# A change to a kernel

A Trainium2 kernel in raw Bass. Each change is traced through the code before it is run; then its result is given, and at the end why.

## The inputs

From the reference program:

~~~python
kernel_name = 'mk_adaln_ffn_d2_seqx_r8_b1fe20'
~~~

The reference program's inputs, by name, type and shape:

~~~text
x: float32 [8, 128, 512]
itok_B_3_7: int32 [8]
itok_B_1_7: int32 [8]
L0_cond_weight: float32 [8, 512, 512]
L0_ffn_weight: float32 [512, 512]
L0_ffn_bias: float32 [512]
L0_ffn_lora_A: float32 [3, 16, 512]
L0_ffn_lora_B: float32 [3, 512, 16]
L0_ffn_lora_start_indices: int32 [4]
L1_cond_weight: float32 [512, 512]
L1_cond_bias: float32 [512]
L1_cond_lora_a_weights: float32 [8, 16, 512]
L1_cond_lora_b_weights: float32 [8, 512, 16]
L1_cond_scaling_factors: float32 [8]
L1_ffn_W: float32 [512, 512]
L1_ffn_b: float32 [512]
L1_ffn_A: float32 [512, 32]
L1_ffn_Bmat: float32 [32, 512]
L1_ffn_LiMEs: float32 [8, 32]
~~~

## The kernel

This version passes the check below. Parts that the changes do not touch are left out, as marked.

~~~python
from contextlib import ExitStack
import concourse.bass as bass
from concourse import mybir
F32 = mybir.dt.float32
F32R = mybir.dt.float32r
I32 = mybir.dt.int32
ALU = mybir.AluOpType
ACT = mybir.ActivationFunctionType
AX = mybir.AxisListType
P = 128
EPS = 1e-6
GAMMA = 0.5
SOFT_TOPK_TEMP = 0.5
ALPHA = 16.0
NB, S, D = 8, 128, 512
C = D // P
NP = NB // 2
NL0, NL1, RANK = 3, 8, 16
K1 = NB * RANK
R, NE = 32, 8
NS = R + 2 * NE
SCALING = ALPHA / R
IDS = NB + 1 + NL0 + 1
EARLY = {"small": C * NS, "b1c": C, "b2c": C, "b3": 1, "ids": IDS}
AL = {"a_t": C * P, "l_t": NE}
LATE = {"bias": D, "bm": D, "lr": R}
G = 4
K2 = 2 * RANK
REST = slice(4 * RANK, 6 * RANK)
def width(pack):
    return sum(pack.values())
def place(pack, name):
    at = 0
    for n, w in pack.items():
        if n == name:
            return slice(at, at + w)
        at += w
def build(nc, x, W0, W1, W23, g0, g1, scale, early, al, late, b0_rows, be_rows, out):
    ctx = ExitStack()
    with ctx:
        def sb(name, shape, dt=F32):
            return ctx.enter_context(nc.sbuf_tensor(name, shape, dt))
        def sem(name):
            return ctx.enter_context(nc.semaphore(name))
        RING = 3
        w_in = sb("w_in", [P, RING, C * D])
        w_hi = sb("w_hi", [P, 2, C, D], F32R)
        w_lo = sb("w_lo", [P, 2, C, D], F32R)
        w1_hi = sb("w1_hi", [P, C, D], F32R)
        w1_lo = sb("w1_lo", [P, C, D], F32R)
# ... lines 51 to 62 left out
        b0 = sb("b0", [P, NP, D], F32R)
        be = sb("be", [P, NP, D + NS], F32R)
# ... lines 65 to 101 left out
        rows1 = x_in[:, NP - 1].rearrange("p c s -> p (c s)")
        rows0 = x_in[:, NP - 2].rearrange("p c s -> p (c s)")
        ae_rows = c0_row[0:2 * NS, 1]
        def flat(ap):
            return ap.rearrange("p c s -> p (c s)")
        b1_hi = flat(c0_hi[:, 1, 0:2]).rearrange("p (c k) -> p c k", k=K1)
        b1_lo = flat(c0_hi[:, 1, 2:4]).rearrange("p (c k) -> p c k", k=K1)
        b0_parts = flat(c0_lo[:, 1]).rearrange("p (t d) -> p t d", t=2)
# ... lines 110 to 121 left out
        lg, lgd, mx, sub, ex, prob, gate, wgt, tot = (
            free[1][:, NB * (P + place(spots, n).start):NB * (P + place(spots, n).stop)]
            .rearrange("p (b e) -> p b e", b=4 if n == "tot" else NB) for n in spots)
        zp_hi = flat(c0_hi[:, 1, 0:1]).rearrange("p (b r) -> p b r", b=NB)
        z_parts = c0_hi[:, 0].rearrange("p c s -> p (c s)").rearrange("p (b s) -> p b s", b=NB)
        out_sb = free[2].rearrange("p (n d) -> p n d", d=D)
        bank = [ctx.enter_context(nc.psum_tensor(f"bank{n}", [P, D], F32)) for n in range(8)]
        w23_landed = [sem(f"w23_landed{c}") for c in range(C)]
        w2_0_landed = sem("w2_0_landed")
        w_landed = [[sem(f"w_landed{b}_{h}") for h in range(2)] for b in range(NB)]
        w1_landed = [sem(f"w1_landed{h}") for h in range(2)]
        x_landed = [sem(f"x_landed{i}") for i in range(NP)]
        early_landed, al_landed = sem("early_landed"), sem("al_landed")
        g0_landed, g1_landed, s_landed = sem("g0_landed"), sem("g1_landed"), sem("s_landed")
        b0_stored, be_stored, w3_landed = sem("b0_stored"), sem("be_stored"), sem("w3_landed")
        b0_landed, be_landed = sem("b0_landed"), sem("be_landed")
        late_landed = sem("late_landed")
        out_stored = [sem(f"out_stored{n}") for n in range(4)]
        ident_zero, ident_done, iota_done = sem("ident_zero"), sem("ident_done"), sem("iota_done")
        warm_done, ones_r_done = sem("warm_done"), sem("ones_r_done")
        rows_step, rows_done = sem("rows_step"), sem("rows_done")
        bw_step, bw_hi_done, bw_lo_done = sem("bw_step"), sem("bw_hi_done"), sem("bw_lo_done")
        ones_done, ldiag_step = sem("ones_done"), sem("ldiag_step")
        ident_r_done, bm_hi_done, bm_done = sem("ident_r_done"), sem("bm_hi_done"), sem("bm_done")
        id_step, adapters_done, block_done = sem("id_step"), sem("adapters_done"), sem("block_done")
        a0_ready, a0_hi_done, a0_done = sem("a0_ready"), sem("a0_hi_done"), sem("a0_done")
        b0_hi_done, b0_done = sem("b0_hi_done"), sem("b0_done")
        a1_ready, a1_hi_done, a1_done = sem("a1_ready"), sem("a1_hi_done"), sem("a1_done")
        b1_ready, b1_hi_done, b1_lo_done = sem("b1_ready"), sem("b1_hi_done"), sem("b1_lo_done")
        b2_hi_done, b2_lo_done = sem("b2_hi_done"), sem("b2_lo_done")
        w2_hi0_done, w2_hi_done, w2_lo_done = sem("w2_hi0_done"), sem("w2_hi_done"), sem("w2_lo_done")
# ... lines 153 to 178 left out
        out_ready, out_done = sem("out_ready"), sem("out_done")
        def chunk(ap, c):
            return ap[:, P * c:P * (c + 1)]
        def tok(ap, b):
            return ap[..., S * (b % 2):S * (b % 2 + 1)]
        def columns(step):
            return slice(0, D) if step < NB - 1 else slice(D // 2 * (step - NB + 1), D // 2 * (step - NB + 2))
        def f32(ap):
            return ap.bitcast(F32)
        def w23_in(c, which):
            at = 2 * D * (c % 2) + D * which
            return w_in[:, c // 2, at:at + D]
        order = [0, 1, 2, "w1"] + list(range(3, NB))
        def w_slot(b):
            n = order.index(b)
            return (n + 2) % RING
        def raw(b, h):
            half = C * D // 2
            return w_in[:, w_slot(b), half * h:half * (h + 1)].rearrange("p (c d) -> p c d", d=D)
        def part(ap, h):
            return ap[:, 2 * h:2 * h + 2]
        w3_slot, W3_AFTER = (len(order) + 2) % RING, order[len(order) - 3]
        w3_again = w_in[:, w3_slot].rearrange("p (c d) -> p c d", d=D)
        def pairs(ap):
            return ap.rearrange("p (n k) -> p n k", k=K2)
        engines = ctx.enter_context(nc.Block())
        @engines.sync
        def _(sp):
            def load_x(i):
                sp.dma_start(flat(x_in[:, i]), x[i]).then_inc(x_landed[i], 16)
            def load_w23(c):
                at = 2 * D * (c % 2)
                sp.dma_start(w_in[:, c // 2, at:at + 2 * D], W23[c]).then_inc(w23_landed[c], 16)
            sp.dma_start(w_in[:, 0, D:2 * D], W23[0][:, D:2 * D]).then_inc(w23_landed[0], 16)
            load_w23(1)
            load_w23(2)
# ... lines 215 to 217 left out
            slot, half = w_slot("w1"), C * D // 2
            sp.wait_ge(w_landed[2][1], 16)
            sp.wait_ge(w_hi_done, 2)
            sp.wait_ge(w_lo_done, 2)
            for h in range(2):
                sp.dma_start(w_in[:, slot, half * h:half * (h + 1)],
                             W1[:, half * h:half * (h + 1)]).then_inc(w1_landed[h], 16)
            def spread(parts, rows, stored):
                src = f32(parts[:, 0]).unsqueeze(1).to_broadcast([P, G - 1, parts.shape[-1]])
                sp.dma_start(rows[0:G - 1].rearrange("g p d -> p g d"), src).then_inc(stored, 16)
                sp.dma_start(rows[G - 1], f32(parts[:, 1])).then_inc(stored, 16)
            def gathered(rows):
                return rows.rearrange("g (k i) d -> (g k) (i d)", i=NP)
            sp.wait_ge(b0_hi_done, 1)
            sp.wait_ge(b0_done, 1)
            spread(b0_parts, b0_rows, b0_stored)
            sp.wait_ge(b0_stored, 32)
            sp.dma_start(f32(flat(b0[:])), gathered(b0_rows)).then_inc(b0_landed, 16)
            sp.wait_ge(a0_ready, 1)
            sp.wait_ge(w_landed[3][1], 16)
            load_x(2)
            sp.wait_ge(a1_ready, 1)
            load_x(3)
            sp.wait_ge(be_hi_done, 1)
            sp.wait_ge(be_done, 1)
            sp.wait_ge(bes_hi_done, 1)
            sp.wait_ge(bes_done, 1)
            spread(be_parts, be_rows, be_stored)
            sp.wait_ge(be_stored, 32)
            sp.dma_start(f32(flat(be[:])), gathered(be_rows)).then_inc(be_landed, 16)
            sp.wait_ge(al_ready, 1)
            sp.dma_start(late_t[:], late).then_inc(late_landed, 16)
            sp.wait_ge(w_hi_done, 2 * W3_AFTER + 2)
            sp.wait_ge(w_lo_done, 2 * W3_AFTER + 2)
            sp.dma_start(w3_again, W23.rearrange("c p n -> p c n")[:, :, D:]).then_inc(w3_landed, 16)
            for step in range(NB + 1):
                b, at = min(step, NB - 1), columns(step)
                sp.wait_ge(out_done, step + 1)
                sp.dma_start(out[b][:, at], out_sb[:, b % 4, at]).then_inc(out_stored[b % 4], 16)
            for n in range(4):
                sp.wait_ge(out_stored[n], 32 if n < 3 else 48)
        @engines.gpsimd
        def _(pool):
            def load_w(b):
                slot = w_slot(b)
                n = order.index(b)
                if n == 1:
                    pool.wait_ge(w2_lo_done, 2)
                    pool.wait_ge(w3_lo_done, 2)
                elif n == 2:
                    pool.wait_ge(w2_lo_done, 4)
                    pool.wait_ge(w3_lo_done, 4)
                elif n >= 3 and order[n - 3] == "w1":
                    pool.wait_ge(w1_hi_done, 2)
                    pool.wait_ge(w1_lo_done, 2)
                elif n >= 3:
                    pool.wait_ge(w_hi_done, 2 * order[n - 3] + 2)
                    pool.wait_ge(w_lo_done, 2 * order[n - 3] + 2)
                half = C * D // 2
                for h in range(2):
                    row = bass.IndirectOffsetOnAxis(ap=rows_i[:, h, b:b + 1], axis=0)
                    nc.gpsimd.indirect_dma_start(w_in[:, slot, half * h:half * (h + 1)], None, W0,
                                                 row).then_inc(w_landed[b][h], 16)
            nc.gpsimd.iota(rows_i[:], [[1, 2], [0, NB]], base=0, channel_multiplier=2)
            nc.gpsimd.iota(part_i[:], [[0, 5]], base=0, channel_multiplier=1).then_inc(iota_done, 1)
            nc.gpsimd.memset(ident[:], 0.0).then_inc(ident_zero, 1)
            pool.wait_ge(ident_zero, 1)
            nc.gpsimd.affine_select(out=ident[:], in_=ident[:], compare_op=ALU.not_equal, fill=1.0, base=0,
                                    pattern=[[-1, P]], channel_multiplier=1).then_inc(ident_done, 1)
            nc.gpsimd.memset(ones_f[:], 1.0).then_inc(ones_done, 1)
            pool.wait_ge(rows_done, 1)
            load_w(0)
            pool.wait_ge(adapters_done, 1)
            row1 = bass.IndirectOffsetOnAxis(ap=adapter_i[:, 1:2], axis=0)
            nc.gpsimd.indirect_dma_start(rows1, None, g1, row1).then_inc(g1_landed, 16)
            load_w(1)
            pool.wait_ge(adapters_done, 2)
            row0 = bass.IndirectOffsetOnAxis(ap=adapter_i[:, 0:1], axis=0)
            nc.gpsimd.indirect_dma_start(rows0, None, g0, row0).then_inc(g0_landed, 16)
            nc.gpsimd.indirect_dma_start(s_c[:], None, scale, row1).then_inc(s_landed, 16)
            load_w(2)
            pool.wait_ge(b0_stored, 32)
            for b in range(3, NB):
                load_w(b)
            pool.wait_ge(late_landed, 16)
            nc.gpsimd.affine_select(out=l_diag[:], in_=l_rep.unsqueeze(1).to_broadcast([NB * NE, NB, R]),
                                    compare_op=ALU.is_ge, fill=0.0, base=0, pattern=[[-NE, NB], [0, R]],
                                    channel_multiplier=1).then_inc(ldiag_step, 1)
            pool.wait_ge(ldiag_step, 1)
            nc.gpsimd.affine_select(out=l_diag[:], in_=l_diag[:], compare_op=ALU.is_ge, fill=0.0,
                                    base=NE - 1, pattern=[[NE, NB], [0, R]],
                                    channel_multiplier=-1).then_inc(ldiag_step, 1)
        @engines.scalar
        def _(act):
            def x_high(i):
                act.wait_ge(x_landed[i], 16)
                nc.scalar.copy(x_hi[:, i], x_in[:, i]).then_inc(x_hi_done, 1)
            def w_high(b, half=range(2)):
                for h in half:
                    if b >= 2 and h == 0:
                        act.wait_ge(c0_ready, b - 1)
                    elif b == 1 and h == 0:
                        act.wait_ge(ae_ready, 1)
                    act.wait_ge(w_landed[b][h], 16)
                    nc.scalar.copy(part(w_hi[:, b % 2], h), raw(b, h)).then_inc(w_hi_done, 1)
            def w1_high(half):
                act.wait_ge(be_ready, 1)
                for h in half:
                    act.wait_ge(w1_landed[h], 16)
                    nc.scalar.copy(part(w1_hi[:], h), raw("w1", h)).then_inc(w1_hi_done, 1)
            def m_high(m):
                act.wait_ge(m_ready, m + 1)
                nc.scalar.copy(m_hi[:, m], bank[m][:]).then_inc(m_hi_done, 1)
            def low0_high(i):
                act.wait_ge(block_done, 1)
                act.wait_ge(low0_ready, i + 1)
                if i >= 1:
                    act.wait_ge(y_ready, 2 * i)
                for j in range(2):
                    at = slice(S * j, S * (j + 1))
                    last = nc.scalar.activation(low0[:, at], bank[6][:, at], ACT.Copy, scale=block[:, j:j + 1])
                last.then_inc(low0_hi_done, 1)
            def low1_high(i):
                act.wait_ge(low1_ready, i + 1)
                if i == 0:
                    act.wait_ge(be_stored, 32)
                for j in range(2):
                    last = nc.scalar.activation(low1[:, 2 * i + j], bank[7][:, S * j:S * (j + 1)], ACT.Copy,
                                                scale=block[:, j:j + 1])
                last.then_inc(low1_hi_done, 1)
            def adapters_high(t, ps):
                return nc.scalar.copy(t[:, :, 1:], pairs(ps).unsqueeze(2).to_broadcast([P, C * NP, G - 1, K2]))
            def save_c0(b):
                if b == 1:
                    act.wait_ge(aet_ready, 1)
                if b >= 2:
                    act.wait_ge(c0t_ready, b - 1)
                act.wait_ge(c0_ready, b + 1)
                nc.scalar.copy(c0_row[:, b % 2], bank[b % 2][:]).then_inc(c0_saved, 1)
            def c0_high(b):
                if b >= 4:
                    act.wait_ge(y_ready, 2 * (b // 2 - 1))
                act.wait_ge(c0t_ready, b + 1)
                nc.scalar.copy(tok(c0_hi[:, (b // 2) % 2], b),
                               bank[2 + b % 2][:].rearrange("p (c s) -> p c s", s=S)).then_inc(c0t_hi_done, 1)
            def x1_high(i, h):
                act.wait_ge(x1_summed, 2 * i + h + 1)
                nc.scalar.copy(part(x_hi[:, i], h), part(x_in[:, i], h)).then_inc(x1_hi_done, 1)
            act.dma_start(w_in[:, 0, 0:D], W23[0][:, 0:D]).then_inc(w2_0_landed, 16)
            act.dma_start(early_t[:], early).then_inc(early_landed, 16)
            act.dma_start(late_t[0:R, 0:width(AL)], al).then_inc(al_landed, 16)
            for c in range(C):
                act.wait_ge(w23_landed[c], 16)
# ... lines 371 to 384 left out
            for m in range(C):
                m_high(m)
            act.wait_ge(b1_ready, 1)
            nc.scalar.copy(flat(b1_hi), bank[7][:]).then_inc(b1_hi_done, 1)
            act.wait_ge(g0_landed, 16)
            nc.scalar.copy(b0_parts[:, 0], rows0[:, D:2 * D]).then_inc(b0_hi_done, 1)
            act.wait_ge(ae_ready, 1)
            nc.scalar.copy(ae_rows, bank[5][0:2 * NS, :]).then_inc(ae_saved, 1)
# ... lines 393 to 396 left out
            act.wait_ge(s_landed, 16)
            nc.scalar.activation(be_parts[:, 0, 0:D], bank[4][:], ACT.Copy, scale=s_c[:]).then_inc(be_hi_done, 1)
            save_c0(1)
            c0_high(0)
            act.wait_ge(a0_ready, 1)
            adapters_high(a0, bank[6][:]).then_inc(a0_hi_done, 1)
            w1_high((0,))
# ... lines 404 to 406 left out
            act.wait_ge(smalls_ready, 1)
            nc.scalar.activation(bes_f[:], bank[7][:, 0:NS], ACT.Copy, scale=s_c[:]).then_inc(bes_saved, 1)
            low0_high(0)
            w_high(3)
            act.wait_ge(a1_ready, 1)
            adapters_high(a1, bank[5][:]).then_inc(a1_hi_done, 1)
            x_high(2)
# ... lines 414 to 450 left out
            act.wait_ge(gate_in, 1)
            nc.scalar.activation(gate[:], gate[:], ACT.Exp, scale=-1.0 / SOFT_TOPK_TEMP).then_inc(gate_exp, 1)
            act.wait_ge(zp_hi_done, 1)
            hi2 = f32(zp_hi[:]).unsqueeze(2).to_broadcast([P, NB, 2, R])
# ... lines 455 to 460 left out
        def _(dve):
            def x_low(i):
                dve.wait_ge(x_hi_done, i + 1)
                nc.vector.tensor_tensor(x_lo[:, i], x_in[:, i], f32(x_hi[:, i]), ALU.subtract).then_inc(x_lo_done, 1)
            def w_low(b, half=range(2)):
                for h in half:
                    if b >= 2 and h == 0:
                        dve.wait_ge(c0_ready, b - 1)
                    elif b == 1 and h == 0:
                        dve.wait_ge(ae_ready, 1)
                    dve.wait_ge(w_hi_done, 2 * b + h + 1)
                    nc.vector.tensor_tensor(part(w_lo[:, b % 2], h), raw(b, h), f32(part(w_hi[:, b % 2], h)),
                                            ALU.subtract).then_inc(w_lo_done, 1)
            def c0_low(b):
                if b >= 4:
                    dve.wait_ge(y_ready, 2 * (b // 2 - 1))
                dve.wait_ge(c0t_hi_done, b + 1)
                nc.vector.tensor_tensor(tok(c0_lo[:, (b // 2) % 2], b),
                                        bank[2 + b % 2][:].rearrange("p (c s) -> p c s", s=S),
                                        f32(tok(c0_hi[:, (b // 2) % 2], b)), ALU.subtract).then_inc(c0t_lo_done, 1)
            def low0_low(i):
                if i >= 1:
                    dve.wait_ge(y_ready, 2 * i)
                dve.wait_ge(low0_hi_done, i + 1)
                for j in range(2):
                    at = slice(S * j, S * (j + 1))
                    last = nc.vector.scalar_tensor_tensor(low0[REST, at], bank[6][REST, at],
                                                          block[REST, j:j + 1], f32(low0[REST, at]),
                                                          ALU.mult, ALU.subtract)
                last.then_inc(low0_lo_done, 1)
            def low1_low(i):
                dve.wait_ge(low1_hi_done, i + 1)
                for j in range(2):
                    b = 2 * i + j
                    last = nc.vector.scalar_tensor_tensor(low1[REST, b], bank[7][REST, S * j:S * (j + 1)],
                                                          block[REST, j:j + 1], f32(low1[REST, b]),
                                                          ALU.mult, ALU.subtract)
                last.then_inc(low1_lo_done, 1)
            def small_saved(i):
                dve.wait_ge(zt_ready, i + 1)
                nc.vector.tensor_scalar(z_t[:, 2 * S * i:2 * S * (i + 1)],
                                        bank[ZT_BANK[i]][0:2 * NS, 0:2 * S],
                                        bias_small[:, 0:1], None, ALU.add).then_inc(zt_saved, 1)
            def m_low(m):
                dve.wait_ge(m_hi_done, m + 1)
                nc.vector.tensor_tensor(m_lo[:, m], bank[m][:], f32(m_hi[:, m]),
                                        ALU.subtract).then_inc(m_lo_done, 1)
            def x1_low(i, h):
                dve.wait_ge(x1_hi_done, 2 * i + h + 1)
                nc.vector.tensor_tensor(part(x_lo[:, i], h), part(x_in[:, i], h), f32(part(x_hi[:, i], h)),
                                        ALU.subtract).then_inc(x1_lo_done, 1)
            def x1_sum(i, h):
                dve.wait_ge(y_ready, 2 * i + h + 1)
                for m in (2 * h, 2 * h + 1):
                    y = bank[4 + h][:, 2 * S * (m % 2):2 * S * (m % 2 + 1)]
                    last = nc.vector.scalar_tensor_tensor(x_in[:, i, m], y, bias1_c[:, m:m + 1], x_in[:, i, m],
                                                          ALU.add, ALU.add)
                last.then_inc(x1_summed, 1)
            steps = [0]
            def step(ins):
                steps[0] += 1
                ins.then_inc(id_step, 1)
            def w0_rows():
                dve.wait_ge(iota_done, 1)
                dve.wait_ge(early_landed, 16)
                id0_i = ids_i[:, 0:NB].unsqueeze(1).to_broadcast([P, 2, NB])
                nc.vector.scalar_tensor_tensor(rows_i[:], id0_i, float(2 * P), rows_i[:], ALU.mult,
                                               ALU.add).then_inc(rows_done, 1)
            def adapter_rows():
                def bits(at, shift, mask):
                    step(nc.vector.tensor_scalar(part_i[:, at:at + 1], part_i[:, 0:1], shift, mask,
                                                 ALU.logical_shift_right, ALU.bitwise_and))
                bits(1, 0, NP - 1)
                bits(2, 2, RANK - 1)
                bits(3, 6, 1)
                bits(4, 4, 1)
                step(nc.vector.tensor_copy(ids_f[:], ids_i[:, NB:]))
                dve.wait_ge(id_step, steps[0])
                step(nc.vector.tensor_copy(part_f[:], part_i[:]))
                dve.wait_ge(id_step, steps[0])
                pair, rank, second, stacked = (part_f[:, n:n + 1] for n in (1, 2, 3, 4))
                step(nc.vector.scalar_tensor_tensor(count[:, 0:1], pair, 2.0, second, ALU.mult, ALU.add))
                step(nc.vector.tensor_scalar(block[:, 0:1], stacked, 0.0, None, ALU.is_equal))
                nc.vector.tensor_scalar(block[:, 1:2], stacked, 1.0, None, ALU.is_equal).then_inc(block_done, 1)
                nc.vector.scalar_tensor_tensor(adapter_i[:, 1:2], ids_f[:, 0:1], float(RANK), rank,
                                               ALU.mult, ALU.add).then_inc(adapters_done, 1)
                dve.wait_ge(id_step, steps[0])
                step(nc.vector.tensor_scalar(started[:], ids_f[:, 1:], count[:, 0:1], None, ALU.is_le))
                dve.wait_ge(id_step, steps[0])
                step(nc.vector.tensor_reduce(count[:, 1:2], started[:], AX.X, ALU.add))
                dve.wait_ge(id_step, steps[0])
                step(nc.vector.tensor_scalar(count[:, 2:3], count[:, 1:2], -1.0, 0.0, ALU.add, ALU.max))
                dve.wait_ge(id_step, steps[0])
                nc.vector.scalar_tensor_tensor(adapter_i[:, 0:1], count[:, 2:3], float(RANK), rank,
                                               ALU.mult, ALU.add).then_inc(adapters_done, 1)
                dve.wait_ge(block_done, 1)
            nc.vector.memset(warm[:], 0.0).then_inc(warm_done, 1)
            for c in range(C):
# ... lines 559 to 562 left out
                nc.vector.tensor_tensor(w1_lo[:, c], w23_in(c, 1), f32(w1_hi[:, c]),
                                        ALU.subtract).then_inc(w3_lo_done, 1)
                dve.wait_ge(w2_hi_done if c else w2_hi0_done, c or 1)
                nc.vector.tensor_tensor(w_lo[:, 1, c], w23_in(c, 0), f32(w_hi[:, 1, c]),
                                        ALU.subtract).then_inc(w2_lo_done, 1)
# ... lines 568 to 584 left out
            dve.wait_ge(b1_hi_done, 1)
            nc.vector.tensor_tensor(flat(b1_lo), bank[7][:], f32(flat(b1_hi)), ALU.subtract).then_inc(b1_lo_done, 1)
            dve.wait_ge(b0_hi_done, 1)
            nc.vector.tensor_tensor(b0_parts[:, 1], rows0[:, D:2 * D], f32(b0_parts[:, 0]),
# ... lines 589 to 657 left out
            low1_low(NP - 2)
            dve.wait_ge(w3_landed, 16)
            dve.wait_ge(c0t_ready, NB - 1)
            dve.wait_ge(late_landed, 16)
# ... lines 662 to 668 left out
            def small_sum(h):
                dve.wait_ge(zr_ready, h + 1)
                ps = bank[ZR_BANK[h]][:, 0:4 * 2 * NS].rearrange("p (b n) -> p b n", n=2 * NS)
                nc.vector.tensor_copy(zr[:, 4 * h:4 * h + 4], ps[:, :, 0:NS]).then_inc(zr_step, 1)
                dve.wait_ge(zr_step, h + 1)
                nc.vector.tensor_tensor(zr[:, 4 * h:4 * h + 4], ps[:, :, NS:2 * NS], zr[:, 4 * h:4 * h + 4],
                                        ALU.add).then_inc(zr_done, 1)
# ... lines 676 to 685 left out
            nc.vector.tensor_reduce(top[:], zr[:, :, R:NS].rearrange("p b (g e) -> p g b e", g=2), AX.XY, ALU.max,
                                    apply_absolute_value=True).then_inc(top_done, 1)
            dve.wait_ge(topt_ready, 1)
            nc.vector.tensor_reduce(r2[:, 0:1], bank[4][0:2, 0:S].rearrange("p (n two) -> p n two", two=2)[:, :, 1],
                                    AX.X, ALU.max).then_inc(r_step, 1)
            dve.wait_ge(r_step, 1)
            nc.vector.tensor_scalar(r2[:, 1:2], r2[:, 0:1], EPS, None, ALU.max).then_inc(r_step, 1)
            dve.wait_ge(r_step, 2)
            nc.vector.reciprocal(r2[:, 0:1], r2[:, 1:2]).then_inc(r_step, 1)
# ... lines 695 to 698 left out
            dve.wait_ge(lg_step, 1)
            nc.vector.tensor_scalar(lgd[:], zr[:, :, R + NE:NS], r_b[:, 1:2], None, ALU.mult).then_inc(lg_step, 1)
            dve.wait_ge(lg_step, 2)
            nc.vector.scalar_tensor_tensor(lg[:], zr[:, :, R:R + NE], r_b[:, 0:1], lgd[:], ALU.mult,
                                           ALU.add).then_inc(lg_step, 1)
            dve.wait_ge(lg_step, 3)
            for b in range(NB):
                last = nc.vector.max(mx[:, b], lg[:, b])
            last.then_inc(lg_step, 1)
            dve.wait_ge(lg_step, 4)
            nc.vector.tensor_tensor(sub[:, :, 0:NE], lg[:], mx[:, :, 0:1].to_broadcast([P, NB, NE]), ALU.subtract)
# ... lines 710 to 721 left out
            dve.wait_ge(gate_exp, 1)
            nc.vector.tensor_scalar(gate[:], gate[:], 1.0, None, ALU.add).then_inc(prob_step, 1)
            dve.wait_ge(prob_step, 4)
            nc.vector.reciprocal(gate[:], gate[:]).then_inc(prob_step, 1)
# ... lines 726 to 729 left out
            dve.wait_ge(prob_step, 7)
            nc.vector.tensor_scalar(tot[:, 3], tot[:, 2], 1e-9, None, ALU.add).then_inc(prob_step, 1)
            dve.wait_ge(prob_step, 8)
            nc.vector.reciprocal(tot[:, 0], tot[:, 3]).then_inc(prob_step, 1)
# ... lines 734 to 758 left out
        def _(pe):
            mm = nc.tensor.matmul
            def product(o, parts, start=True, stop=True):
                for n, (st, mv) in enumerate(parts):
                    ins = mm(o, st, mv, start=start and n == 0, stop=stop and n == len(parts) - 1)
                return ins
            def three(hi, lo, mhi, mlo):
                return [(hi, mhi), (hi, mlo), (lo, mhi)]
            def wide(o, at, parts):
                for n, (st, mv) in enumerate(parts):
                    ins = mm(o[:, at:at + mv.shape[-1]], st, mv, start=n == 0, stop=n == len(parts) - 1)
                return ins
            def layer_a(b):
                i = b // 2
                if b >= 2:
                    pe.wait_ge(c0_saved, b - 1)
                else:
                    pe.wait_ge(m_lo_done, b + 1)
                pe.wait_ge(x_hi_done, i + 1)
                pe.wait_ge(x_lo_done, i + 1)
                for h in range(2):
                    pe.wait_ge(w_hi_done, 2 * b + h + 1)
                    pe.wait_ge(w_lo_done, 2 * b + h + 1)
                    parts = []
                    for c in (2 * h, 2 * h + 1):
                        parts += three(tok(x_hi[:, i, c], b), tok(x_lo[:, i, c], b), w_hi[:, b % 2, c], w_lo[:, b % 2, c])
                    last = product(bank[b % 2][:], parts, start=h == 0, stop=h == 1)
                last.then_inc(c0_ready, 1)
            def turn_c0(b):
                pe.wait_ge(c0_saved, b + 1)
                if b >= 2:
                    pe.wait_ge(c0t_lo_done, b - 1)
                elif b == 1:
                    pe.wait_ge(m_lo_done, C)
                else:
                    pe.wait_ge(ae_summed, 1)
                for c in range(C):
                    last = nc.tensor.transpose(bank[2 + b % 2][:, S * c:S * (c + 1)], chunk(c0_row[:, b % 2], c),
                                               ident[:])
                last.then_inc(c0t_ready, 1)
            def low_rank(o, adapters, i, hi, lo):
                parts = []
                for c in range(C):
                    st = adapters[:, NP * c + i].rearrange("p g k -> p (g k)")
                    parts += [(st, hi[:, c]), (st, lo[:, c])]
                return product(o, parts)
            def layer_low0(i):
                pe.wait_ge(c0t_lo_done, 2 * i + 2)
                if i >= 1:
                    pe.wait_ge(low0_lo_done, i)
                else:
                    pe.wait_ge(a0_hi_done, 1)
                    pe.wait_ge(a0_done, 1)
                low_rank(bank[6][:, 0:2 * S], a0, i, c0_hi[:, i % 2], c0_lo[:, i % 2]).then_inc(low0_ready, 1)
            def layer_b(i, h):
                if i >= 1:
                    pe.wait_ge(x1_summed, 2 * (i - 1) + h + 1)
                elif h == 0:
                    pe.wait_ge(w1_hi_done, 2)
                    pe.wait_ge(w1_lo_done, 2)
                    pe.wait_ge(be_hi_done, 1)
                    pe.wait_ge(be_done, 1)
                    pe.wait_ge(b0_landed, 16)
                else:
                    pe.wait_ge(a1_hi_done, 1)
                    pe.wait_ge(a1_done, 1)
                for m in (2 * h, 2 * h + 1):
                    o = bank[4 + h][:, 2 * S * (m % 2):2 * S * (m % 2 + 1)]
                    parts = []
                    for c in range(C):
                        parts += three(chunk(w1_hi[:, c], m), chunk(w1_lo[:, c], m),
                                       c0_hi[:, i % 2, c], c0_lo[:, i % 2, c])
                    product(o, parts, stop=False)
                    pe.wait_ge(low0_lo_done, i + 1)
                    last = product(o, [(chunk(b0[:, i], m), low0[:])], start=False)
                last.then_inc(y_ready, 1)
            def layer_low1(i):
                pe.wait_ge(x1_lo_done, 2 * i + 2)
                if i >= 1:
                    pe.wait_ge(low1_lo_done, i)
                else:
                    pe.wait_ge(a1_done, 1)
                    pe.wait_ge(bes_summed, 1)
                    pe.wait_ge(bsm_step, 1)
                low_rank(bank[7][:, 0:2 * S], a1, i, x_hi[:, i], x_lo[:, i]).then_inc(low1_ready, 1)
            def turn_rows(o, rows, by_pair):
                for c in range(C):
                    to = chunk(o[:], c)
                    last = nc.tensor.transpose(to.rearrange("p (i k) -> p k i", k=K2) if by_pair else to, chunk(rows, c),
                                               ident[:])
                return last
            def m_chunk(c):
                pe.wait_ge(w2_hi_done if c else w2_hi0_done, c or 1)
                pe.wait_ge(w3_hi_done, c + 1)
                for m in range(C):
                    mm(bank[m][:], chunk(w_hi[:, 1, c], m), w1_hi[:, c], start=c == 0, stop=False)
                pe.wait_ge(w3_lo_done, c + 1)
                for m in range(C):
                    mm(bank[m][:], chunk(w_hi[:, 1, c], m), w1_lo[:, c], start=False, stop=False)
                pe.wait_ge(w2_lo_done, c + 1)
                for m in range(C):
                    mm(bank[m][:], chunk(w_lo[:, 1, c], m), w1_hi[:, c], start=False, stop=False)
            pe.wait_ge(warm_done, 1)
            for _ in range(9):
                mm(bank[5][:], warm[:], warm[:].unsqueeze(1).to_broadcast([P, C, P]), start=True, stop=True)
            for c in range(C - 1):
                m_chunk(c)
            pe.wait_ge(al_landed, 16)
            for c in range(C):
                last = mm(bank[4][:, NE * c:NE * (c + 1)], a_t[:, c], l_t, start=True, stop=True)
            last.then_inc(al_ready, 1)
            m_chunk(C - 1)
            pe.wait_ge(ident_r_done, 1)
            for m in range(C):
                mm(chunk(bank[m][:], m), ident_r[:], ident_r[:], start=False, stop=True).then_inc(m_ready, 1)
            pe.wait_ge(small_lo_done, 1)
            parts = []
            for c in range(C):
                parts += [(small_parts[:, c], w_hi[:, 1, c]), (small_parts[:, c], w_lo[:, 1, c])]
            product(bank[5][0:2 * NS, :], parts).then_inc(ae_ready, 1)
            pe.wait_ge(g1_landed, 16)
            pe.wait_ge(ident_done, 1)
            turn_rows(bank[7], rows1[:, D:2 * D], False).then_inc(b1_ready, 1)
            layer_a(0)
            pe.wait_ge(b1_hi_done, 1)
            pe.wait_ge(b1_lo_done, 1)
            parts = []
            for c in range(C):
                parts += three(b1_hi[:, c], b1_lo[:, c], w1_hi[:, c], w1_lo[:, c])
            pe.wait_ge(small_done, 1)
            product(bank[4][:], parts).then_inc(be_ready, 1)
            pe.wait_ge(ae_saved, 1)
            pe.wait_ge(m_lo_done, 3)
            for c in range(C):
                last = nc.tensor.transpose(bank[2][:, 2 * NS * c:2 * NS * (c + 1)], chunk(ae_rows, c),
                                           ident[0:2 * NS, 0:2 * NS])
            last.then_inc(aet_ready, 1)
            pe.wait_ge(g0_landed, 16)
            turn_rows(bank[6], rows0[:, 0:D], True).then_inc(a0_ready, 1)
            layer_a(1)
            turn_c0(0)
            for i in range(1, NP):
                layer_a(2 * i)
                if i == 1:
                    turn_c0(1)
                    pe.wait_ge(b2_lo_done, 1)
                    parts = []
                    for c in range(C):
                        parts += [(b1_hi[:, c], small_parts[:, c]), (b1_lo[:, c], small_parts[:, c, 0:NS])]
                    wide(bank[7], 0, parts)
                    product(bank[7][0:2 * NS, 2 * NS:2 * NS + 2],
                            [(small_parts[:, c], b2_parts[:, c]) for c in range(C)]).then_inc(smalls_ready, 1)
                    turn_rows(bank[5], rows1[:, 0:D], True).then_inc(a1_ready, 1)
                layer_low0(i - 1)
                if i >= 2:
                    layer_low1(i - 2)
                layer_b(i - 1, 0)
                turn_c0(2 * i)
                layer_a(2 * i + 1)
                layer_b(i - 1, 1)
                turn_c0(2 * i + 1)
            def small_outputs(i):
                parts = []
                for c in range(C):
                    parts += [(ae[:, c], x_hi[:, i, c]), (ae[:, c], x_lo[:, i, c])]
                o = bank[ZT_BANK[i]][:, 0:2 * S]
                product(o[0:2 * NS], parts[:-1], stop=False)
                pe.wait_ge(low1_lo_done, i + 1)
                mm(o[0:NS], be[:, i, D:], low1[:, 2 * i:2 * i + 2].rearrange("p b s -> p (b s)"), start=False, stop=False)
                product(o[0:2 * NS], parts[-1:], start=False).then_inc(zt_ready, 1)
            def turn_small(i):
                pe.wait_ge(zt_saved, i + 1)
                for b in (2 * i, 2 * i + 1):
                    at = 2 * NS * (b % 4)
                    last = nc.tensor.transpose(bank[ZR_BANK[b // 4]][:, at:at + 2 * NS], z_t[:, S * b:S * (b + 1)],
                                               ident[0:2 * NS, 0:2 * NS])
                if i % 2 == 1:
                    last.then_inc(zr_ready, 1)
            def second_layer(b, chunks=range(C), step=None):
                i = b // 2
                o, at = OUT_BANK[b if step is None else step], columns(b if step is None else step)
                parts = []
                for c in chunks:
                    parts += three(tok(x_hi[:, i, c], b), tok(x_lo[:, i, c], b), m_hi[:, c, at], m_lo[:, c, at])
                if C - 1 in chunks:
                    parts += [(low1[:, b], be[:, i, at])]
                product(bank[o][:, at], parts, start=0 in chunks, stop=False)
            def routed(b, step=None):
                o, at = OUT_BANK[b if step is None else step], columns(b if step is None else step)
                product(bank[o][:, at], [(z_parts[:, b], bm_parts[:, at])], start=False).then_inc(out_ready, 1)
            pe.wait_ge(ae_hi_done, 1)
            pe.wait_ge(ae_done, 1)
            pe.wait_ge(be_landed, 16)
            pe.wait_ge(c0_saved, NB)
            small_outputs(0)
            small_outputs(1)
            layer_low0(NP - 1)
            layer_low1(NP - 2)
            layer_b(NP - 1, 0)
            layer_b(NP - 1, 1)
            pe.wait_ge(x1_summed, 2 * NP - 1)
            small_outputs(2)
            pe.wait_ge(low0_lo_done, NP)
            turn_small(0)
            turn_small(1)
# ... lines 964 to 978 left out
            pe.wait_ge(top_done, 1)
            nc.tensor.transpose(bank[4][0:2, 0:S], top[:], ident[:]).then_inc(topt_ready, 1)
            second_layer(1, range(3, C))
            pe.wait_ge(r_done, 1)
            pe.wait_ge(ones_done, 1)
            mm(bank[4][:, S:S + 2], ones_f[0:2], r2d[:], start=True, stop=True).then_inc(rb_ready, 1)
            second_layer(2)
            second_layer(3)
# ... lines 987 to 993 left out
            mm(bank[4][:, 256:256 + NB * R], w_tok, l_diag[:].rearrange("k b r -> k (b r)"), start=True,
               stop=True).then_inc(pm_ready, 1)
            second_layer(4, range(1, C))
            pe.wait_ge(zs_hi_done, 1)
            pe.wait_ge(zs_lo_done, 1)
            for b in range(NB):
                last = nc.tensor.transpose(bank[4 + b // 4][:, S * (b % 4):S * (b % 4 + 1)],
                                           zs[:, b].rearrange("p g r -> p (g r)"), ident[:])
                if b % 4 == 3:
                    last.then_inc(zst_ready, 1)
            second_layer(5)
            pe.wait_ge(zst_saved, 2)
# ... lines 1006 to 1012 left out
ZT_BANK = [0, 1, 4, 5]
ZR_BANK = [6, 2]
OUT_BANK = [0, 1, 3, 2, 7, 6, 0, 1, 3]
def kernel(**inputs):
# ... lines 1017 to 1020 left out
    def turned(w):
        t = np.swapaxes(w, -1, -2)
        t = t.reshape(*t.shape[:-2], C, P, t.shape[-1])
        return np.moveaxis(t, -3, -2)
    def packed(pack, rows, **arrays):
        a = np.zeros((rows, width(pack)), np.float32)
        for name, t in arrays.items():
            t = t.reshape(t.shape[0], -1)
            at = place(pack, name)
            a[0:t.shape[0], at.start:at.start + t.shape[1]] = t
        return a
    A, W3 = v["L1_ffn_A"], v["L1_ffn_W"]
    small = np.zeros((P, C, NS), np.float32)
    small[:, :, 0:R] = turned(A.T)
    small[:, :, R:R + NE] = turned(W3[0:NE])
    b3 = np.zeros((P, 1), np.float32)
    b3[R:R + NE, 0] = v["L1_ffn_b"][0:NE]
    bias = np.zeros((P, D), np.float32)
    bias[0] = v["L1_ffn_b"]
    def table(a, b):
        return np.concatenate([a, np.swapaxes(b, 1, 2)], axis=2).reshape(-1, 2 * D)
    g0 = np.concatenate([np.zeros((RANK, 2 * D), np.float32), table(v["L0_ffn_lora_A"], v["L0_ffn_lora_B"])])
    by_rank = np.broadcast_to(v["itok_B_1_7"].reshape(NP, 2).T[:, None, :], (2, RANK, NP))
    ids = np.concatenate([np.broadcast_to(v["itok_B_3_7"], (P, NB)), by_rank.reshape(P, 1),
                          np.broadcast_to(v["L0_ffn_lora_start_indices"], (P, NL0 + 1))], axis=1).astype(np.int32)
    arrays = {
        "x": turned(v["x"].reshape(NP, 2 * S, D)).reshape(NP, P, C * 2 * S),
        "W0": turned(v["L0_cond_weight"]).reshape(-1, C * D // 2),
        "W1": turned(v["L0_ffn_weight"]).reshape(P, C * D),
        "W23": np.concatenate([v["L1_cond_weight"].reshape(C, P, D), turned(W3).transpose(1, 0, 2)], axis=2),
        "g0": g0,
        "g1": table(v["L1_cond_lora_a_weights"], v["L1_cond_lora_b_weights"]),
        "scale": np.repeat(v["L1_cond_scaling_factors"], RANK).reshape(-1, 1),
        "early": packed(EARLY, P, small=small, b1c=v["L0_ffn_bias"].reshape(C, P).T, b2c=v["L1_cond_bias"].reshape(C, P).T, b3=b3,
                        ids=np.ascontiguousarray(ids).view(np.float32)),
        "al": packed(AL, R, a_t=A.T, l_t=v["L1_ffn_LiMEs"].T),
        "late": packed(LATE, P, bias=bias, bm=np.concatenate([v["L1_ffn_Bmat"]] * 4), lr=np.concatenate([v["L1_ffn_LiMEs"]] * NB)),
    }
    nc = bacc.Bacc("TRN2", target_bir_lowering=False, num_devices=1)
    sent, args = {}, []
    for name, a in arrays.items():
        sent["in_" + name] = np.ascontiguousarray(a)
        args.append(nc.dram_tensor("in_" + name, a.shape, mybir.dt.from_np(a.dtype), kind="ExternalInput").ap())
    args.append(nc.dram_tensor("b0_rows", (G, K1, D), F32, kind="Internal").ap())
    args.append(nc.dram_tensor("be_rows", (G, K1, D + NS), F32, kind="Internal").ap())
    args.append(nc.dram_tensor("out_dram", (NB, S, D), F32, kind="ExternalOutput").ap())
    build(nc, *args)
    r = run_bass_kernel_spmd(nc, [sent], core_ids=[0])
    return r.results[0]["out_dram"]
~~~

## The check

Each version is built for the chip and then run in the instruction-level simulator with its race detector on. The run must end, and the outputs must be finite and agree with the reference within bounds. A version can fail by a data race, a semaphore race, a deadlock, NaN or inf, wrong values, a read of memory that it has not written, or a refusal by the build. The simulator fills memory that was never written with NaN and refuses most reads of bytes that still belong to an earlier tile.

## Change 1, to the kernel above

~~~diff
--- before.py
+++ after.py
@@ -35,7 +35,7 @@
         if n == name:
             return slice(at, at + w)
         at += w
-def build(nc, x, W0, W1, W23, g0, g1, scale, early, al, late, b0_rows, be_rows, out):
+def build(nc, x, W0, W1, W23, g0, g1, scale, early, al, late, be_rows, out):
     ctx = ExitStack()
     with ctx:
         def sb(name, shape, dt=F32):
@@ -133,7 +133,7 @@
         x_landed = [sem(f"x_landed{i}") for i in range(NP)]
         early_landed, al_landed = sem("early_landed"), sem("al_landed")
         g0_landed, g1_landed, s_landed = sem("g0_landed"), sem("g1_landed"), sem("s_landed")
-        b0_stored, be_stored, w3_landed = sem("b0_stored"), sem("be_stored"), sem("w3_landed")
+        be_stored, w3_landed = sem("be_stored"), sem("w3_landed")
         b0_landed, be_landed = sem("b0_landed"), sem("be_landed")
         late_landed = sem("late_landed")
         out_stored = [sem(f"out_stored{n}") for n in range(4)]
@@ -227,12 +227,13 @@
                 sp.dma_start(rows[0:G - 1].rearrange("g p d -> p g d"), src).then_inc(stored, 16)
                 sp.dma_start(rows[G - 1], f32(parts[:, 1])).then_inc(stored, 16)
             def gathered(rows):
-                return rows.rearrange("g (k i) d -> (g k) (i d)", i=NP)
+                return rows.rearrange("g (i k) d -> g k i d", i=NP)
             sp.wait_ge(b0_hi_done, 1)
             sp.wait_ge(b0_done, 1)
-            spread(b0_parts, b0_rows, b0_stored)
-            sp.wait_ge(b0_stored, 32)
-            sp.dma_start(f32(flat(b0[:])), gathered(b0_rows)).then_inc(b0_landed, 16)
+            for i in range(NP):
+                for g in range(G):
+                    sp.dma_start(f32(b0[K2 * g:K2 * (g + 1), i]),
+                                 f32(b0_parts[K2 * i:K2 * (i + 1), 0 if g < G - 1 else 1])).then_inc(b0_landed, 16)
             sp.wait_ge(a0_ready, 1)
             sp.wait_ge(w_landed[3][1], 16)
             load_x(2)
@@ -244,7 +245,8 @@
             sp.wait_ge(bes_done, 1)
             spread(be_parts, be_rows, be_stored)
             sp.wait_ge(be_stored, 32)
-            sp.dma_start(f32(flat(be[:])), gathered(be_rows)).then_inc(be_landed, 16)
+            for g in range(G):
+                sp.dma_start(f32(be[K2 * g:K2 * (g + 1)]), gathered(be_rows)[g]).then_inc(be_landed, 16)
             sp.wait_ge(al_ready, 1)
             sp.dma_start(late_t[:], late).then_inc(late_landed, 16)
             sp.wait_ge(w_hi_done, 2 * W3_AFTER + 2)
@@ -296,7 +298,7 @@
             nc.gpsimd.indirect_dma_start(rows0, None, g0, row0).then_inc(g0_landed, 16)
             nc.gpsimd.indirect_dma_start(s_c[:], None, scale, row1).then_inc(s_landed, 16)
             load_w(2)
-            pool.wait_ge(b0_stored, 32)
+            pool.wait_ge(b0_landed, 16 * NP * G // 2)
             for b in range(3, NB):
                 load_w(b)
             pool.wait_ge(late_landed, 16)
@@ -530,9 +532,9 @@
                 def bits(at, shift, mask):
                     step(nc.vector.tensor_scalar(part_i[:, at:at + 1], part_i[:, 0:1], shift, mask,
                                                  ALU.logical_shift_right, ALU.bitwise_and))
-                bits(1, 0, NP - 1)
-                bits(2, 2, RANK - 1)
-                bits(3, 6, 1)
+                bits(1, 5, NP - 1)
+                bits(2, 0, RANK - 1)
+                bits(3, 4, 1)
                 bits(4, 4, 1)
                 step(nc.vector.tensor_copy(ids_f[:], ids_i[:, NB:]))
                 dve.wait_ge(id_step, steps[0])
@@ -818,7 +820,7 @@
                     pe.wait_ge(w1_lo_done, 2)
                     pe.wait_ge(be_hi_done, 1)
                     pe.wait_ge(be_done, 1)
-                    pe.wait_ge(b0_landed, 16)
+                    pe.wait_ge(b0_landed, 16 * NP * G)
                 else:
                     pe.wait_ge(a1_hi_done, 1)
                     pe.wait_ge(a1_done, 1)
@@ -841,10 +843,10 @@
                     pe.wait_ge(bes_summed, 1)
                     pe.wait_ge(bsm_step, 1)
                 low_rank(bank[7][:, 0:2 * S], a1, i, x_hi[:, i], x_lo[:, i]).then_inc(low1_ready, 1)
-            def turn_rows(o, rows, by_pair):
+            def turn_rows(o, rows):
                 for c in range(C):
                     to = chunk(o[:], c)
-                    last = nc.tensor.transpose(to.rearrange("p (i k) -> p k i", k=K2) if by_pair else to, chunk(rows, c),
+                    last = nc.tensor.transpose(to, chunk(rows, c),
                                                ident[:])
                 return last
             def m_chunk(c):
@@ -878,7 +880,7 @@
             product(bank[5][0:2 * NS, :], parts).then_inc(ae_ready, 1)
             pe.wait_ge(g1_landed, 16)
             pe.wait_ge(ident_done, 1)
-            turn_rows(bank[7], rows1[:, D:2 * D], False).then_inc(b1_ready, 1)
+            turn_rows(bank[7], rows1[:, D:2 * D]).then_inc(b1_ready, 1)
             layer_a(0)
             pe.wait_ge(b1_hi_done, 1)
             pe.wait_ge(b1_lo_done, 1)
@@ -894,7 +896,7 @@
                                            ident[0:2 * NS, 0:2 * NS])
             last.then_inc(aet_ready, 1)
             pe.wait_ge(g0_landed, 16)
-            turn_rows(bank[6], rows0[:, 0:D], True).then_inc(a0_ready, 1)
+            turn_rows(bank[6], rows0[:, 0:D]).then_inc(a0_ready, 1)
             layer_a(1)
             turn_c0(0)
             for i in range(1, NP):
@@ -908,7 +910,7 @@
                     wide(bank[7], 0, parts)
                     product(bank[7][0:2 * NS, 2 * NS:2 * NS + 2],
                             [(small_parts[:, c], b2_parts[:, c]) for c in range(C)]).then_inc(smalls_ready, 1)
-                    turn_rows(bank[5], rows1[:, 0:D], True).then_inc(a1_ready, 1)
+                    turn_rows(bank[5], rows1[:, 0:D]).then_inc(a1_ready, 1)
                 layer_low0(i - 1)
                 if i >= 2:
                     layer_low1(i - 2)
@@ -948,7 +950,7 @@
                 product(bank[o][:, at], [(z_parts[:, b], bm_parts[:, at])], start=False).then_inc(out_ready, 1)
             pe.wait_ge(ae_hi_done, 1)
             pe.wait_ge(ae_done, 1)
-            pe.wait_ge(be_landed, 16)
+            pe.wait_ge(be_landed, 16 * G)
             pe.wait_ge(c0_saved, NB)
             small_outputs(0)
             small_outputs(1)
@@ -1040,7 +1042,7 @@
     def table(a, b):
         return np.concatenate([a, np.swapaxes(b, 1, 2)], axis=2).reshape(-1, 2 * D)
     g0 = np.concatenate([np.zeros((RANK, 2 * D), np.float32), table(v["L0_ffn_lora_A"], v["L0_ffn_lora_B"])])
-    by_rank = np.broadcast_to(v["itok_B_1_7"].reshape(NP, 2).T[:, None, :], (2, RANK, NP))
+    by_rank = np.repeat(v["itok_B_1_7"], RANK)
     ids = np.concatenate([np.broadcast_to(v["itok_B_3_7"], (P, NB)), by_rank.reshape(P, 1),
                           np.broadcast_to(v["L0_ffn_lora_start_indices"], (P, NL0 + 1))], axis=1).astype(np.int32)
     arrays = {
@@ -1061,7 +1063,6 @@
     for name, a in arrays.items():
         sent["in_" + name] = np.ascontiguousarray(a)
         args.append(nc.dram_tensor("in_" + name, a.shape, mybir.dt.from_np(a.dtype), kind="ExternalInput").ap())
-    args.append(nc.dram_tensor("b0_rows", (G, K1, D), F32, kind="Internal").ap())
     args.append(nc.dram_tensor("be_rows", (G, K1, D + NS), F32, kind="Internal").ap())
     args.append(nc.dram_tensor("out_dram", (NB, S, D), F32, kind="ExternalOutput").ap())
     build(nc, *args)
~~~

### Trace

**Step 1. The diff, hunk by hunk.**
- `build` signature: `b0_rows` leaves.
- Semaphores: `b0_stored` leaves; `b0_landed` stays.
- SP, `gathered`: the row order becomes `g (i k) d -> g k i d`.
- SP, b0: the two `spread` stores, the wait and the load become 16 SBUF-to-SBUF DMAs, each adding 16 to `b0_landed`.
- SP, be: one load becomes four, each adding 16 to `be_landed`.
- Pool: `b0_stored >= 32` becomes `b0_landed >= 16 * NP * G // 2`.
- DVE `adapter_rows`: pair, rank and second come from bits 5, 0 and 4.
- PE `layer_b`: `b0_landed >= 256`.
- PE `turn_rows`: the permuted PSUM output leaves, for banks 5 and 6; bank 7 never had it.
- PE tail: `be_landed >= 64`.
- Host: `by_rank` becomes `np.repeat(..., RANK)`; the `b0_rows` tensor leaves.

**Step 2. Names and arguments.** The `b0_rows` parameter and its `dram_tensor` argument go together, so `be_rows` and `out` keep their places. Every printed use of `b0_stored` and `b0_rows` is replaced. The name `be_stored` is still declared, and is used by `spread(be_parts, ...)` and `low1_high`.

**Step 3. Row order.** NP = 4, RANK = 16, K2 = 32. The old partition was p = 4k + i, with k = 16j + r. Hence pair was bits 0-1, rank bits 2-5 and second bit 6. The new p is 32i + 16j + r: pair is `bits(1, 5, 3)`, rank `bits(2, 0, 15)`, second `bits(3, 4, 1)`. At p = 0 this gives (0, 0, 0); at p = 53 it gives pair 1, second 1, rank 5; at p = 127 it gives (3, 1, 15). The batch number is `2*pair + second` = 3 for p = 53, and `by_rank[53]` is entry 53 // 16 = 3. These agree. `stacked` serves partition 32g + 16j + r of low0 and low1, where j is still bit 4.

**Step 4. A sides.** The old transpose sent source column 4k + i to output column 32i + k. The new source column is already 32i + k, so the plain `transpose` gives the same bank contents. `pairs(ps)` then reads groups of 32 columns as before. Banks 5 and 6 keep the layout `low_rank` expects.

**Step 5. B side of layer 1.** `b1_hi` columns now follow the new p, so the rows of `bank[4]` and `bank[7]` do too. The scales in `s_c` are gathered through `row1`, in the same order. `spread` stores 128 rows per g. For fixed g, `gathered(be_rows)[g]` is [32, 4, 560]: element (k, i) is row 32i + k. The destination `be[32g:32g+32]` is [32, 4, 560]. Four loads cover 128 partitions, and 4 * 16 = 64 is what PE waits for. SP waits for `be_stored >= 32`, the total of the two stores, before reading the DRAM rows. No gap there.

**Step 6. B side of layer 0.** The destination `b0[32g:32g+32, i]` is [32, 512]; the source is `b0_parts[32i:32i+32, 0 or 1]`, also [32, 512]. First trip: i = 0, g = 0 moves the high part of rows 0-31 to partitions 0-31. A middle trip, i = 2, g = 1, moves rows 64-95 to partitions 32-63, pair 2. The last, i = 3, g = 3, moves the low part of rows 96-127 to partitions 96-127, pair 3. All of b0 is covered once, with hi in groups 0-2 and lo in group 3, as before. Both sides are viewed as F32 and dimension 0 alone walks partitions.

**Step 7. Is the source overwritten while these DMAs read it?** `b0_parts` is `c0_lo[:, 1]`. Writers are `b0_hi_done` and `b0_done`, both waited for by SP before the loop. The next printed writer is `c0_low(2)`, which needs `c0t_hi_done >= 3`, hence `c0t_ready >= 3`, hence `turn_c0(2)`. In PE order for i = 1, `layer_b(0, 0)` stands before `turn_c0(2)` and waits for `b0_landed >= 256`. All 16 DMAs add exactly 256, so every read is complete. The reuse of the source is covered. `load_x(2)` overwrites `rows0` only after SP's waits for `b0_hi_done` and `b0_done` and for `a0_ready`, so both readers are finished.

**Step 8. Can the Pool wait deadlock?** SP needs `g0_landed` data through ACT and DVE, and Pool issues that gather before its wait. SP issues all 16 DMAs before waiting for `w_landed[3][1]`, which Pool raises later. The count 128 is reached. No cycle is visible.

**Step 9. What does Pool's count 128 mean?** The value is 16 * 4 * 4 // 2 = 128, out of 256. SP issues the 16 DMAs back to back, with no wait between any two, all onto one semaphore. Do the first eight have to be the ones that meet it? The Trainium skill's DMA page says the completion order is not FIFO per issuing engine, and that with two DMAs in flight on one semaphore a later one's early increments can fill the count. So 128 may come from the eight DMAs of i = 0 and 1, or from a mixture with those of i = 2 and 3. DMAs 9 to 16 are not held back until Pool has seen 128: they need no answer from Pool. The wait can therefore be met by different increments.

**Step 10. Does that ambiguity damage data?** After the wait Pool runs `load_w(3)`: order index 4, slot (4 + 2) % 3 = 0, guarded by `w_hi_done >= 4` and `w_lo_done >= 4` for W0 of batch 1. It writes `w_in`, not b0 or `c0_lo`. The printed lines show this wait only pacing the gathers. Values stay right; the check nonetheless counts semaphore races as failures.

**Step 11. Other shared counts.** PE's 256 on `b0_landed` and 64 on `be_landed` are totals, met only when every increment has arrived. The old `b0_stored >= 32` was also a total of two stores. The half count is the only intermediate one on a semaphore with unordered DMAs in flight. Aliases and some waits in the left-out lines cannot be checked, but they cannot order DMAs 1-8 before 9-16 in the printed SP loop.

**Step 12. Forecast.** Layout, coverage, reuse and progress all hold. The one fault is Pool's `wait_ge(b0_landed, 128)`, ambiguous on every schedule because sixteen unordered DMAs feed it. A semaphore race is expected to be reported first; the residual doubt is whether the detector treats DMAs of one queue as ordered.

Verdict before the run: it fails with a semaphore race (chance of passing: 20 in 100).

### Result

The version failed with a semaphore race.

~~~text
SemaphoreRace: Pool (I-170) waits for semaphore $134 b0_landed >= 128, which can be met by SP (I-65) (incremented it to 16), SP (I-66) (incremented it to 32), SP (I-67) (incremented it to 48), SP (I-68) (incremented it to 64), SP (I-69) (incremented it to 80), SP (I-70) (incremented it to 96), SP (I-71) (incremented it to 112), SP (I-72) (incremented it to 128) and also by SP (I-69) (incremented it to 80), SP (I-70) (incremented it to 96), SP (I-71) (incremented it to 112), SP (I-72) (incremented it to 128), SP (I-73) (incremented it to 144), SP (I-74) (incremented it to 160), SP (I-75) (incremented it to 176), SP (I-76) (incremented it to 192): on hardware the wait may pass after either.
~~~

## Trying a fix

Step 9 found this: Pool (I-170) waits for `b0_landed` >= 128, which I-65 to I-72 or I-69 to I-76 of SP can meet. A repair needs a count with one set of increments; the total, 256, needs no further semaphore. No other printed wait has this slip.

~~~diff
--- before.py
+++ after.py
@@ -299,5 +299,5 @@
             nc.gpsimd.indirect_dma_start(s_c[:], None, scale, row1).then_inc(s_landed, 16)
             load_w(2)
-            pool.wait_ge(b0_landed, 16 * NP * G // 2)
+            pool.wait_ge(b0_landed, 16 * NP * G)
             for b in range(3, NB):
                 load_w(b)
~~~

With 256, all sixteen increments are needed, so no other set can meet the wait. Progress holds: SP issues all sixteen DMAs before `sp.wait_ge(w_landed[3][1], 16)`, and their inputs need only gathers that Pool issues earlier. PE already waits for the same total. The order of rows and the reuse of `b0_parts` were traced as sound; the left-out lines carry the remaining risk of a fault that the first one hid. Chance of passing: 88 in 100.

The patched version passed the check.

The run confirms that the total removes the ambiguity; the patched version was not run on a chip. The patch adds more order than needed: Pool now holds `load_w(3)` until the DMAs of i = 2 and 3 have landed too, which gives up the start at half that the change set. The forecast's "need only gathers" is too narrow: ACT raises `b0_hi_done` after its `m_high` copies and `b1_ready`.

## Why change 1 failed

The rule is that, among DMAs that share a semaphore, an increment which a wait does not count must be ordered after the wait, or after the increments that it does count. Here it is ordered after neither. The Trainium skill's DMA page gives the ground: completion is not FIFO per issuing engine. In the earlier kernel, `b0_stored >= 32` was the total of two stores.

On a chip the wait could pass early, but in the printed lines it only paces `load_w(3)` onwards; these loads write `w_in` under their own waits on `w_hi_done` and `w_lo_done`, or for `load_w(5)` on `w1_hi_done` and `w1_lo_done`.

The trace in hindsight. The forecast before the run was right. Step 9 decided it, and step 11 rightly separated the totals 256 and 64 from the intermediate 128.

Step 7 miscounts with "so both readers are finished": `rows0` has three, the ACT copy, the DVE subtract and PE's `turn_rows`. The three waits it names cover them, if `b0_done` is raised by that subtract, whose increment is in the left-out lines, so its conclusion stands. Its closure for the source, PE's wait for 256, holds in the patched version too.

Step 4 names the wrong axis: the output column of `transpose` is the source row (partition) of `rows`, not its column, so it is source row 4k + i that went to column 32i + k; its conclusion stands.

The doubt in step 12 about one queue's DMAs is settled: the checker does not take these completions as ordered.

To carry over. When a change splits one transfer into several DMAs on one semaphore, check every wait below the full total: unless something orders the DMAs issued beyond that count after the wait, or after the increments that it counts, other increments can meet it. This holds even where the wait only paces work.
